# A change to a kernel

A Trainium2 kernel in raw Bass for eight cores. Each change is traced through the code before it is run; then its result is given, and at the end why.

## The inputs

From the reference program:

~~~python
kernel_name = 'mk_prb_d1_jaxref_1024_f3efc2'
def setup_inputs(seed: int = 0):
    np.random.seed(seed)
    _w = jnp.asarray
    def _L0_attn_setup():
        import jax, jax.numpy as jnp
        import numpy as np
        NUM_HEADS = 16
        DIM = 1024
        HARMONICS = 32
        B, L = (2, 2048)
        def holo_linear(x, basis, phase, amp):
            resonance = jnp.einsum('bli,hi->blh', x, basis)
            w = amp * jnp.cos(phase)
            return jnp.einsum('blh,oh->blo', resonance, w)
        key = jax.random.key(seed)
        ks = jax.random.split(key, 13)
        two_pi = 2.0 * np.pi
        def make_proj(k0, k1):
            basis = jax.random.normal(k0, (HARMONICS, DIM), dtype=jnp.float32)
            basis = basis / jnp.linalg.norm(basis, axis=1, keepdims=True)
            phase = jax.random.normal(k1, (DIM, HARMONICS), dtype=jnp.float32) * two_pi
            amp = jnp.ones((DIM, HARMONICS), dtype=jnp.float32) / HARMONICS
            return (basis, phase, amp)
        x = jax.random.normal(ks[0], (B, L, DIM), dtype=jnp.float32)
        bq, pq, aq = make_proj(ks[1], ks[2])
        bk, pk, ak = make_proj(ks[3], ks[4])
        bv, pv, av = make_proj(ks[5], ks[6])
        bo, po, ao = make_proj(ks[7], ks[8])
        return {'x': x, 'basis_q': bq, 'phase_q': pq, 'amp_q': aq, 'basis_k': bk, 'phase_k': pk, 'amp_k': ak, 'basis_v': bv, 'phase_v': pv, 'amp_v': av, 'basis_o': bo, 'phase_o': po, 'amp_o': ao}
    _L0_attn_in = _L0_attn_setup()
    def _L0_ffn_setup():
        import jax, jax.numpy as jnp
        import numpy as np
        B, S, D = (1, 2048, 1024)
        E, K, F = (8, 2, 1408)
        NS = 2
        SCALE = 2.5
        def _swiglu_mlp(x, wg, wu, wd):
            return jax.nn.silu(x @ wg) * (x @ wu) @ wd
        key = jax.random.key(seed)
        ks = jax.random.split(key, 8)
        s = 0.02
        return {'hidden_states': jax.random.normal(ks[0], (B, S, D), jnp.float32), 'gate_w': jax.random.normal(ks[1], (E, D), jnp.float32) * s, 'w_gate': jax.random.normal(ks[2], (E, D, F), jnp.float32) * s, 'w_up': jax.random.normal(ks[3], (E, D, F), jnp.float32) * s, 'w_down': jax.random.normal(ks[4], (E, F, D), jnp.float32) * s, 'sw_gate': jax.random.normal(ks[5], (D, F * NS), jnp.float32) * s, 'sw_up': jax.random.normal(ks[6], (D, F * NS), jnp.float32) * s, 'sw_down': jax.random.normal(ks[7], (F * NS, D), jnp.float32) * s}
    _L0_ffn_in = _L0_ffn_setup()
    _d = {
        "L0_attn_x": _L0_attn_in["x"],
        "L0_attn_basis_q": _L0_attn_in["basis_q"],
        "L0_attn_phase_q": _L0_attn_in["phase_q"],
        "L0_attn_amp_q": _L0_attn_in["amp_q"],
        "L0_attn_basis_k": _L0_attn_in["basis_k"],
        "L0_attn_phase_k": _L0_attn_in["phase_k"],
        "L0_attn_amp_k": _L0_attn_in["amp_k"],
        "L0_attn_basis_v": _L0_attn_in["basis_v"],
        "L0_attn_phase_v": _L0_attn_in["phase_v"],
        "L0_attn_amp_v": _L0_attn_in["amp_v"],
        "L0_attn_basis_o": _L0_attn_in["basis_o"],
        "L0_attn_phase_o": _L0_attn_in["phase_o"],
        "L0_attn_amp_o": _L0_attn_in["amp_o"],
        "L0_ffn_gate_w": _L0_ffn_in["gate_w"],
        "L0_ffn_w_gate": _L0_ffn_in["w_gate"],
        "L0_ffn_w_up": _L0_ffn_in["w_up"],
        "L0_ffn_w_down": _L0_ffn_in["w_down"],
        "L0_ffn_sw_gate": _L0_ffn_in["sw_gate"],
        "L0_ffn_sw_up": _L0_ffn_in["sw_up"],
        "L0_ffn_sw_down": _L0_ffn_in["sw_down"],
    }
    _x0 = _d["L0_attn_x"]
    _d["L0_attn_x"] = jax.random.normal(jax.random.fold_in(jax.random.key(seed), 1), (8, 2048, 1024), dtype=_x0.dtype)
    del _x0
    return _d
~~~

## The kernel

This version passes the check below. Parts that the changes do not touch are left out, as marked.

~~~python
import numpy as np
from contextlib import ExitStack
import concourse.bass as bass
import concourse.mybir as mybir
from concourse.bass_utils import run_bass_kernel_spmd
F32 = mybir.dt.float32
BF16 = mybir.dt.bfloat16
I32 = mybir.dt.int32
U32 = mybir.dt.uint32
AF = mybir.ActivationFunctionType
ALU = mybir.AluOpType
AX = mybir.AxisListType.X
T = 2048
D = 1024
NC8 = 8
NT = 16
NTG = 4
HARM = 32
E = 8
FE = 1408
NFM = 11
NFS = 22
BIG = 100.0
EPS_LN = 1e-5
TWO_PI = 6.283185307179586
HALF_PI = 1.5707963267948966
INV_2PI = 1.0 / TWO_PI
PI_LO = 3.1415925
MAIN_T = 8
OV = 4
OV_T = 4
NTILE = E * MAIN_T + OV * OV_T
NUNIT = E + OV
XN = 8
YN = 4
SKIP = 1048576.0
NSTEP = 256
NGRP = 11
PX_STEP = 24
OH_STEP = 40
def tiles_of(u):
    return MAIN_T if u < E else OV_T
def tile0(u):
    return u * MAIN_T if u < E else E * MAIN_T + (u - E) * OV_T
def blocks_of(u):
    return 2 if u < E else 1
def block0(u):
    return 2 * u if u < E else 2 * E + (u - E)
def spread(items, first, last, into):
    n = len(items)
    for k, it in enumerate(items):
        into[first + (k * (last - first)) // n].append(it)
def fill_plan():
    plan = [[] for _ in range(NSTEP + 1)]
    def gu(half):
        out = []
        for c in range(NFS):
            for tg in (2 * half, 2 * half + 1):
                out += [("G", c, tg), ("U", c, tg)]
        return out
    def down(tg):
        return [("D", tg * 4 + tt, d, part) for tt in range(4) for d in range(2)
                for part in range(3)]
    spread(gu(0), 1, 110, plan)
# ... lines 65 to 69 left out
    for qb in range(3):
        put = False
        for s in range(64 * (qb + 1) + 5, NSTEP):
            for k, it in enumerate(plan[s]):
                if not put and (it[0] != "D" or it[2] == 0 or it[3] == 0):
                    plan[s].insert(k, ("R", qb))
                    put = True
                    break
            if put:
                break
    plan[NSTEP] = down(3)
    plan[NSTEP].insert(2, ("R", 3))
    return plan
class Marks:
    def __init__(self):
        self.at = {}
    def __getitem__(self, key):
        return self.at.get(key, 1)
class Count:
    def __init__(self, marks, name):
        self.n = 0
        self.marks = marks
        self.name = name
    def up(self, *event):
        self.n += 1
        if event:
            self.marks.at[(self.name,) + event] = self.n
        return self.n
def build_once(M):
    nc = bass.Bass("TRN2", target_bir_lowering=False)
    x_h = nc.dram_tensor("x", [T, D], F32, kind="ExternalInput")
    basis = {p: nc.dram_tensor(f"basis_{p}", [HARM, D], F32, kind="ExternalInput")
             for p in "qkvo"}
    phase = {p: nc.dram_tensor(f"phase_{p}", [D, HARM], F32, kind="ExternalInput")
             for p in "qkvo"}
    amp = {p: nc.dram_tensor(f"amp_{p}", [D, HARM], F32, kind="ExternalInput")
           for p in "qkvo"}
    gate_w_h = nc.dram_tensor("gate_w", [E, D], F32, kind="ExternalInput")
    w_gate_h = nc.dram_tensor("w_gate", [E, D, FE], F32, kind="ExternalInput")
    w_up_h = nc.dram_tensor("w_up", [E, D, FE], F32, kind="ExternalInput")
    w_down_h = nc.dram_tensor("w_down", [E, FE, D], F32, kind="ExternalInput")
    sw_gate_h = nc.dram_tensor("sw_gate", [D, 2 * FE], F32, kind="ExternalInput")
    sw_up_h = nc.dram_tensor("sw_up", [D, 2 * FE], F32, kind="ExternalInput")
    sw_down_h = nc.dram_tensor("sw_down", [2 * FE, D], F32, kind="ExternalInput")
    out_h = nc.dram_tensor("out", [T, D], F32, kind="ExternalOutput")
    xn_h = nc.dram_tensor("xn", [T, D], BF16, kind="Internal")
    kept = [nc.dram_tensor(f"kept_{n}", [OV * 128, NC8 * FE], BF16, kind="Internal") for n in "gud"]
    base = (nc.sbuf_base + 31) // 32 * 32
    def at(name, shape, dtype, offset):
        return nc.alloc_sbuf_tensor_at(name, shape, dtype, offset=base + offset)
    K0 = 204800
    ident_bf = at("ident_bf", [128, 128], BF16, K0)
    ident_f = at("ident_f", [128, 128], F32, K0 + 256)
    wTo = at("wTo", [128, D], BF16, K0 + 768)
    Cpad = at("Cpad", [128, 4 * 128], BF16, K0 + 2816)
    rv = at("rv", [128, NT * HARM], BF16, K0 + 3840)
    ones32 = at("ones32", [128, 32], BF16, K0 + 4864)
    bias = at("bias", [128, 1], F32, K0 + 4928)
    lg_all = at("lg_all", [128, 128], F32, K0 + 4960)
    zeros = at("zeros", [128, 352], BF16, K0 + 7072)
    idxG = at("idxG", [128, NTILE], I32, K0 + 5472)
    wsl = at("wsl", [128, NTILE], F32, K0 + 6112)
    idxWG = at("idxWG", [128, OV], I32, K0 + 6432)
    idxO = at("idxO", [128, E], I32, K0 + 6464)
    nblk = at("nblk", [128, 2 * E + OV], I32, K0 + 6656)
    ntil = at("ntil", [128, NTILE], I32, K0 + 6752)
    xnT = at("xnT", [128, NC8 * T], BF16, 0)
    gring = [at(f"gring{b}", [128, 2 * NC8 * 256], BF16, 32768 + 8192 * b) for b in range(3)]
    rk4 = at("rk4", [128, T], BF16, 57344)
    rq = at("rq", [HARM, T], BF16, 65536)
    U = at("U", [128, 4 * 512], BF16, 61440)
    A = [at(f"A{qb}", [128, 4 * 512], BF16, 69632 + 4096 * qb) for qb in range(NTG)]
# ... lines 142 to 183 left out
    R_ = {n: at("r_" + n, [128, 128], F32, Q0 + 512 * k) for k, n in enumerate(r_names)}
    Q1 = Q0 + 512 * len(r_names)
    c16 = ("m1", "m2", "z", "a", "rw", "w1", "w2", "r1", "r2", "b1", "b2", "t1", "t2", "s1", "s2",
           "wb1", "wb2", "wc1", "wc2")
    C16 = {n: at("c_" + n, [128, 16], F32, Q1 + 64 * k) for k, n in enumerate(c16)}
    Q2 = Q1 + 64 * len(c16)
    i16 = [at(f"i16_{k}", [128, 16], I32, Q2 + 64 * k) for k in range(2)]
# ... lines 191 to 193 left out
    e8 = ("n", "ov", "vo", "bo", "t", "e8")
    E8 = {n: at("e_" + n, [128, 8], F32, Q4 + 32 * k) for k, n in enumerate(e8)}
    Q5 = Q4 + 32 * len(e8)
    v32 = ("ind", "t", "u", "vi")
    V32 = {n: at("v_" + n, [128, OV * E], F32, Q5 + 128 * k) for k, n in enumerate(v32)}
    Q6 = Q5 + 128 * len(v32)
    v4 = ("any", "ev", "mv", "t")
    V4 = {n: at("v4_" + n, [128, OV], F32, Q6 + 32 * k) for k, n in enumerate(v4)}
    Q7 = Q6 + 32 * len(v4)
    iotaP = at("iotaP", [128, 1], F32, Q7)
    lop1 = at("lop1", [128, 1], F32, Q7 + 32)
    nf = at("nf", [128, 2 * E + OV], F32, Q7 + 448)
    tf = at("tf", [128, NTILE], F32, Q7 + 544)
    tq = at("tq", [128, NTILE], F32, Q7 + 864)
    tq2 = at("tq2", [128, NTILE], F32, Q7 + 1184)
    iotaT = at("iotaT", [128, NTILE], F32, Q7 + 1504)
    Q8 = Q7 + 1824
    mb = at("mb", [128, 128], BF16, Q8)
    low = at("low", [128, 128], BF16, Q8 + 256)
    ones128 = at("ones128", [128, 128], BF16, Q8 + 512)
    OHb = [at(f"OHb{k}", [128, 128], BF16, Q8 + 768 + 256 * k) for k in range(4)]
    V = [at(f"V{k}", [128, 5 * NTILE], BF16, Q8 + 1792 + 800 * k) for k in range(4)]
    accT = at("accT", [128, 5 * NTILE], F32, Q8 + 4992)
    wG = [at(f"wG{b}", [128, NC8 * FE], BF16, 81920 * b) for b in range(2)]
    wU = [at(f"wU{b}", [128, NC8 * FE], BF16, 81920 * b + 22528) for b in range(2)]
    y = at("y", [128, YN * D], F32, 45056)
    sg = [at(f"sg{b}", [128, 512], BF16, 61440 + 1024 * b) for b in range(2)]
    xg = at("xg", [128, XN * D], BF16, 65536)
    wD = at("wD", [128, NFM * D], BF16, 126976)
    xT = [at(f"xT{b}", [128, NC8 * 1024], BF16, 149504 + 16384 * b) for b in range(2)]
    hT = at("hT", [128, NFM * 1024], BF16, 182272)
    def xTu(u):
        return xT[u % 2]
    s0 = ExitStack()
    q_hi = [s0.enter_context(nc.psum_tensor(f"q_hi{b}", [128, 1024], BF16)) for b in range(2)]
    q_lo = s0.enter_context(nc.psum_tensor("q_lo", [128, 1024], BF16))
    q_lg = s0.enter_context(nc.psum_tensor("q_lg", [128, 512], F32))
    q_rq = s0.enter_context(nc.psum_tensor("q_rq", [128, 512], F32))
    q_rk = s0.enter_context(nc.psum_tensor("q_rk", [128, 512], F32))
    q_A = [s0.enter_context(nc.psum_tensor(f"q_A{b}", [128, 512], F32)) for b in range(2)]
    s0.close()
    s1 = ExitStack()
    p_sc = s1.enter_context(nc.psum_tensor("p_sc", [128, 2048], F32))
    p_pv = s1.enter_context(nc.psum_tensor("p_pv", [128, 512], F32))
    p_sm = s1.enter_context(nc.psum_tensor("p_sm", [128, 512], F32))
    p_f = [s1.enter_context(nc.psum_tensor(f"p_f{b}", [128, 512], F32)) for b in range(2)]
# ... lines 240 to 244 left out
    plan = fill_plan()
    flat = [(s, it) for s in range(NSTEP + 1) for it in plan[s]]
    def bank_of(it):
        return {"G": 0, "U": 1, "R": 1, "PX": 0, "OH": 1}[it[0]] if it[0] != "D" else it[2]
    before = {}
    held = [None, None]
    for s, it in flat:
        b = bank_of(it)
        before[it] = held[b]
# ... lines 254 to 256 left out
    def v3(t_):
        return t_.ap().rearrange("p (i e) -> p i e", e=8)
    def b3(t_):
        return bass.AP(t_, 0, [[16, 128], [1, 16], [0, 8]])
    def e3(t_):
        return bass.AP(t_, 0, [[8, 128], [0, 16], [1, 8]])
    with ExitStack() as st_sem:
        def sem(name):
            return st_sem.enter_context(nc.semaphore(name))
        pe_done = sem("pe_done")
        vec_done = sem("vec_done")
        act_done = sem("act_done")
        pool_done = sem("pool_done")
# ... lines 270 to 276 left out
        out_sent = [sem(f"out_sent{b}") for b in range(2)]
        wgu_in = [sem(f"wgu_in{b}") for b in range(2)]
        wd_in = sem("wd_in")
        gu_kept = [sem(f"gu_kept{b}") for b in range(2)]
        d_kept = sem("d_kept")
        kept_clear = sem("kept_clear")
        xg_in = [sem(f"xg_in{b}") for b in range(XN)]
        y_in = [sem(f"y_in{b}") for b in range(YN)]
        y_sent = [sem(f"y_sent{b}") for b in range(YN)]
        def sync(e):
            for i in range(NT):
# ... lines 288 to 290 left out
                e.dma_start(x_t[i % 4][:, :], x_h[i * 128:(i + 1) * 128, :]
                            ).then_inc(x_in[i % 4], 16)
                if i >= 3:
                    j = i - 3
                    e.wait_ge(act_done, M["act", "hi", j])
                    e.dma_start(xn_h[j * 128:(j + 1) * 128, :], hi_t[j % 2][:, :]
                                ).then_inc(xn_sent[j % 2], 16)
            for j in range(NT - 3, NT):
                e.wait_ge(act_done, M["act", "hi", j])
                e.dma_start(xn_h[j * 128:(j + 1) * 128, :], hi_t[j % 2][:, :]
                            ).then_inc(xn_sent[j % 2], 16)
            e.wait_ge(vec_done, M["vec", "const"])
            for n, h in enumerate(kept):
                for q in range(OV):
                    e.wait_ge(pe_done, M["pe", "sc", 8 * (n * OV + q)])
                    e.dma_start(h[q * 128:(q + 1) * 128, :].rearrange("p (c j) -> p c j", j=352),
                                bass.AP(zeros, 0, [[352, 128], [0, NC8 * FE // 352], [1, 352]])
                                ).then_inc(kept_clear, 16)
            for i in range(2):
                e.dma_start(xo[i][:, :], x_h[i * 128:(i + 1) * 128, :]).then_inc(xo_in[i], 16)
            for i in range(NT):
                b = i % 2
                e.wait_ge(vec_done, M["vec", "evac", ("D", i, 1, 2)])
                e.dma_start(out_h[i * 128:(i + 1) * 128, :], xo[b][:, :]
                            ).then_inc(out_sent[b], 16)
                if i + 2 < NT:
                    e.wait_ge(out_sent[b], 16 * (i // 2 + 1))
                    e.dma_start(xo[b][:, :], x_h[(i + 2) * 128:(i + 3) * 128, :]
                                ).then_inc(xo_in[b], 16)
            for b in range(YN):
                e.wait_ge(y_sent[b], 16 * NTILE // YN)
        def gpsimd(g):
            C = Count(M, "pool")
            last_row = g.alloc_register("last_row")
            g.reg_mov(last_row, T - 1)
            last_kept = g.alloc_register("last_kept")
            g.reg_mov(last_kept, OV * 128 - 1)
            C.up("iota2d")
            g.iota(iota2d[:, :], [[1, 128]], channel_multiplier=-1,
                   allow_small_or_imprecise_dtypes=True).then_inc(pool_done, 1)
            for k, p in enumerate("qkvo"):
                g.dma_start(bas_bf[:, k * D:(k + 1) * D], basis[p][:, :]).then_inc(basis_in, 16)
            g.dma_start(gw_f[:, :], gate_w_h[:, :]).then_inc(basis_in, 16)
            def load_group(k):
                c0 = (k % NGRP) * 256
                b = k % 3
                for m, w in enumerate((sw_gate_h, sw_up_h)):
                    g.dma_start(gring[b][:, m * 2048:(m + 1) * 2048].rearrange(
                        "p (k f) -> p k f", k=NC8),
                        w[:, c0:c0 + 256].rearrange("(k p) f -> p k f", p=128)
                    ).then_inc(gu_in[b], 16)
# ... lines 342 to 360 left out
            for name, tile, pat, mult, first in (
# ... lines 362 to 365 left out
                    ("e8", E8["e8"][:, :], [[MAIN_T, 8]], 0, 0),
                    ("vi", V32["vi"].ap().rearrange("p (v e) -> p v e", e=8), [[1, OV], [0, 8]],
                     0, 0),
                    ("iotaT", iotaT[:, 0:E * MAIN_T].rearrange("p (e t) -> p e t", t=MAIN_T),
                     [[0, E], [128, MAIN_T]], 0, 0),
                    ("iotaT2", iotaT[:, E * MAIN_T:NTILE].rearrange("p (e t) -> p e t", t=OV_T),
                     [[0, OV], [128, OV_T]], 0, 0)):
                C.up("route_consts")
                g.iota(tile, pat, base=first, channel_multiplier=mult,
                       allow_small_or_imprecise_dtypes=True).then_inc(pool_done, 1)
            for k in range(3, 2 * NGRP):
                kk = k - 3
                half, c = kk // NGRP, (kk % NGRP) * 2 + 1
                g.wait_ge(pe_done, M["pe", "item", ("U", c, 2 * half + 1)])
                load_group(k)
                if k == 10:
                    g.wait_ge(vec_done, M["vec", "tables"])
                    g.wait_ge(pe_done, M["pe", "item", ("OH", NT - 1)])
                    for q in range(2):
                        g.dma_start(
                            Dw[:, q * 11 * D:(q + 1) * 11 * D].rearrange("p (c d) -> p c d", c=11),
                            sw_down_h[q * FE:(q + 1) * FE, :].rearrange("(c p) d -> p c d", p=128)
                        ).then_inc(dw_in, 16)
            def load_w(u, m):
                b = u % 2
                w, h = ((wG, w_gate_h), (wU, w_up_h))[m]
                if u < E:
                    g.dma_start(w[b][:, :], h[u].rearrange("(p c) f -> p (c f)", c=NC8)
                                ).then_inc(wgu_in[b], 16)
                else:
                    g.indirect_dma_start(
                        w[b][:, :], None, kept[m][:, :],
                        bass.IndirectOffsetOnAxis(ap=idxWG[:, u - E:u - E + 1].bitcast(U32), axis=0),
                        bounds_check=last_kept, oob_is_err=False).then_inc(wgu_in[b], 16)
            def load_d(u):
                if u < E:
                    g.dma_start(wD[:, :].rearrange("p (c d) -> p c d", c=NFM),
                                w_down_h[u].rearrange("(c p) d -> p c d", p=128)
                                ).then_inc(wd_in, 16)
                else:
                    g.indirect_dma_start(
                        wD[:, :], None, kept[2][:, :],
                        bass.IndirectOffsetOnAxis(ap=idxWG[:, u - E:u - E + 1].bitcast(U32),
                                                  axis=0),
                        bounds_check=last_kept, oob_is_err=False).then_inc(wd_in, 16)
            def keep(u):
                b = u % 2
                where = bass.IndirectOffsetOnAxis(ap=idxO[:, u:u + 1].bitcast(U32), axis=0)
                g.wait_ge(wgu_in[b], 32 * (u // 2 + 1))
                g.wait_ge(kept_clear, 16 * 3 * OV)
                for w, h in ((wG, kept[0]), (wU, kept[1])):
                    g.indirect_dma_start(h[:, :], where, w[b][:, :], None,
                                         bounds_check=last_kept, oob_is_err=False
                                         ).then_inc(gu_kept[b], 16)
                g.wait_ge(wd_in, 16 * (u + 1))
                g.indirect_dma_start(kept[2][:, :], where, wD[:, :], None,
                                     bounds_check=last_kept, oob_is_err=False).then_inc(d_kept, 16)
            def gathers(u):
                for t in range(tiles_of(u)):
                    a = tile0(u) + t
                    if a >= XN:
                        g.wait_ge(pe_done, M["pe", "xT", a - XN])
                    g.indirect_dma_start(
                        xg[:, (a % XN) * D:(a % XN + 1) * D], None, xn_h[:, :],
                        bass.IndirectOffsetOnAxis(ap=idxG[:, a:a + 1].bitcast(U32), axis=0),
                        bounds_check=last_row, oob_is_err=False).then_inc(xg_in[a % XN], 16)
            def rows_out(a):
                g.indirect_dma_start(
                    y[:, (a % YN) * D:(a % YN + 1) * D], None, out_h[:, :],
                    bass.IndirectOffsetOnAxis(ap=idxG[:, a:a + 1].bitcast(U32), axis=0),
                    bounds_check=last_row, oob_is_err=False).then_inc(y_in[a % YN], 16)
            g.wait_ge(pe_done, M["pe", "sc", 191])
            C.up("xg_clear")
            g.memset(xg[:, :], 0.0).then_inc(pool_done, 1)
            g.wait_ge(pool_done, M["pool", "xg_clear"])
            g.wait_ge(xn_sent[0], 16 * NT // 2)
            g.wait_ge(xn_sent[1], 16 * NT // 2)
            gathers(0)
            g.wait_ge(pe_done, M["pe", "item", ("U", NFS - 1, 3)])
            load_w(0, 0)
            load_w(0, 1)
            g.wait_ge(pe_done, M["pe", "sc", NSTEP - 1])
            C.up("y_clear")
            g.memset(y[:, :], 0.0).then_inc(pool_done, 1)
            gathers(1)
            g.wait_ge(pe_done, M["pe", "merged"])
            for u in range(NUNIT):
                if u:
                    g.wait_ge(pe_done, M["pe", "down", u - 1])
                    if u < E + 1:
                        g.wait_ge(d_kept, 16 * u)
                load_d(u)
                if u + 1 < NUNIT:
                    if u:
                        g.wait_ge(pe_done, M["pe", "gu", u - 1])
                        if u < E + 1:
                            g.wait_ge(gu_kept[(u - 1) % 2], 32 * ((u - 1) // 2 + 1))
                    if u == E - 1:
                        keep(u)
                        g.wait_ge(gu_kept[0], 32 * E // 2)
                        g.wait_ge(gu_kept[1], 32 * E // 2)
                    load_w(u + 1, 0)
                if u == 0:
                    g.wait_ge(pool_done, M["pool", "y_clear"])
                    g.wait_ge(out_sent[0], 16 * NT // 2)
                    g.wait_ge(out_sent[1], 16 * NT // 2)
                else:
                    for b in range(YN):
                        g.wait_ge(y_sent[b], 16 * tile0(u) // YN)
                for t in range(YN):
                    rows_out(tile0(u) + t)
                if u + 1 < NUNIT:
                    load_w(u + 1, 1)
                if u + 2 < NUNIT:
                    gathers(u + 2)
                if u < E - 1:
                    keep(u)
                for t in range(tiles_of(u)):
                    a = tile0(u) + t
                    g.wait_ge(vec_done, M["vec", "y", a])
                    g.indirect_dma_start(
                        out_h[:, :],
                        bass.IndirectOffsetOnAxis(ap=idxG[:, a:a + 1].bitcast(U32), axis=0),
                        y[:, (a % YN) * D:(a % YN + 1) * D], None,
                        bounds_check=last_row, oob_is_err=False).then_inc(y_sent[a % YN], 16)
                    if 2 <= t and t + 2 < tiles_of(u):
                        g.wait_ge(y_sent[(a + 2) % YN], 16 * ((a + 2) // YN))
                        rows_out(a + 2)
        def vector(v):
            C = Count(M, "vec")
            def own():
                if C.n:
                    v.wait_ge(vec_done, C.n)
            v.wait_ge(pool_done, M["pool", "iota2d"])
            C.up()
            v.tensor_single_scalar(ident_bf[:], iota2d[:], 0.0, ALU.is_equal).then_inc(vec_done, 1)
            C.up()
            v.tensor_single_scalar(ident_f[:], iota2d[:], 0.0, ALU.is_equal).then_inc(vec_done, 1)
            C.up()
            v.memset(onesrow[:], 1.0).then_inc(vec_done, 1)
# ... lines 506 to 509 left out
            C.up()
            v.memset(zeros[:], 0.0).then_inc(vec_done, 1)
            C.up()
            v.memset(epsln[:], EPS_LN).then_inc(vec_done, 1)
# ... lines 514 to 529 left out
            v.tensor_copy(bask4.ap().rearrange("p (c r h) -> p c r h", c=NC8, r=4),
                          bass.AP(q_hi[0], 256, [[1024, 128], [32, 8], [0, 4], [1, 32]])
                          ).then_inc(vec_done, 1)
            C.up()
# ... lines 534 to 556 left out
            def norms(i):
                b = i % 2
                v.wait_ge(act_done, M["act", "sqrt", i])
                if i >= 2:
                    v.wait_ge(act_done, M["act", "hi", i - 2])
                    v.wait_ge(pool_done, M["pool", "xf", i - 2])
                C.up()
                v.reciprocal(rs_t[b][:, :], sd_t[b][:, :]).then_inc(vec_done, 1)
                own()
                C.up("stat", i)
                v.scalar_tensor_tensor(nm_t[b][:, :], mv_t[b][:, 0:1], -1.0, rs_t[b][:, :],
                                       ALU.mult, ALU.mult).then_inc(vec_done, 1)
# ... lines 569 to 689 left out
            def routing():
# ... lines 691 to 711 left out
                for m, mk in (("m1", mk1), ("m2", mk2)):
# ... lines 713 to 723 left out
                    C.up()
                    v.tensor_reduce(c["a"][:], v3(eq), AX, ALU.min).then_inc(vec_done, 1)
                    yield
                    own()
# ... lines 728 to 760 left out
                for k, (m, w) in enumerate((("m1", "w1"), ("m2", "w2"))):
# ... lines 762 to 779 left out
                    C.up()
                    v.tensor_copy(c["wc1" if k == 0 else "wc2"][:], c["t1"][:]).then_inc(vec_done, 1)
                    C.up()
                    v.tensor_copy(c["wb1" if k == 0 else "wb2"][:], wbf[3 * k + 1][:]
# ... lines 784 to 787 left out
                yield PX_STEP
                v.wait_ge(pe_done, M["pe", "item", ("PX",)])
                own()
                C.up()
# ... lines 792 to 884 left out
                for i in range(NT):
                    if i:
                        v.wait_ge(pe_done, M["pe", "item", ("OH", i - 1)])
                        own()
                        C.up("evac", ("OH", i - 1))
# ... lines 890 to 894 left out
                    for k in range(2):
                        b_, s_, w_ = ("b1", "s1", "w1") if k == 0 else ("b2", "s2", "w2")
                        o = (2 * i + k) % 4
                        if i >= 2:
                            v.wait_ge(pe_done, M["pe", "item", ("OH", i - 2)])
                        if k == 0:
                            own()
# ... lines 902 to 912 left out
                    yield OH_STEP + 3 * i
                v.wait_ge(pe_done, M["pe", "item", ("OH", NT - 1)])
                own()
                C.up("evac", ("OH", NT - 1))
                v.tensor_tensor(accT[:], accT[:], p_f[1][:, 0:400], ALU.add).then_inc(vec_done, 1)
                yield
                N = NTILE
# ... lines 920 to 961 left out
                def over_v(t_):
                    return bass.AP(t_, 0, [[8, 128], [0, OV], [1, 8]])
# ... lines 964 to 1048 left out
            def evac(it):
                if it[0] in ("PX", "OH"):
                    return
                v.wait_ge(pe_done, M["pe", "item", it])
                if it[0] == "G":
                    _, c, tg = it
# ... lines 1055 to 1059 left out
                elif it[0] == "U":
# ... lines 1061 to 1067 left out
                    if c == 0 and tg >= 2:
                        v.wait_ge(pe_done, M["pe", "item", ("D", (tg - 2) * 4 + 3, 1, 2)])
                    C.up("evac", it)
                    v.scalar_tensor_tensor(hS[tg % 2][:, c * 512:(c + 1) * 512], silu_t[:], 0.5,
# ... lines 1072 to 1084 left out
            def head_group(q):
                gq = q % 4
                v.wait_ge(pe_done, M["pe", "pv", q * 16 + 15])
                if gq == 0 and q:
                    v.wait_ge(pe_done, M["pe", "item", ("R", q // 4 - 1)])
                own()
                C.up()
# ... lines 1092 to 1095 left out
                for h in range(3):
                    own()
                    C.up()
                    v.reciprocal(sum_t[:, h * 176:min(h * 176 + 176, 512)],
                                 sum_t[:, h * 176:min(h * 176 + 176, 512)]).then_inc(vec_done, 1)
                    yield
                own()
# ... lines 1103 to 1120 left out
            for u in range(NUNIT):
                for cf in range(NFM):
                    for blk in range(blocks_of(u)):
# ... lines 1124 to 1126 left out
                        if k == 0:
                            v.wait_ge(pe_done, M["pe", "down", u - 1] if u else M["pe", "merged"])
                            if u == 0:
                                for b in range(2):
# ... lines 1131 to 1136 left out
                for t in range(tiles_of(u)):
                    a = tile0(u) + t
                    v.wait_ge(y_in[a % YN], 16 * (a // YN + 1))
                    for d in range(2):
                        v.wait_ge(pe_done, M["pe", "dn", a, d])
# ... lines 1142 to 1145 left out
        def scalar(s):
            C = Count(M, "act")
            def own():
                if C.n:
                    s.wait_ge(act_done, C.n)
# ... lines 1151 to 1180 left out
            def root(i):
                s.wait_ge(vec_done, M["vec", "aggr", i])
                if i >= 2:
                    s.wait_ge(vec_done, M["vec", "stat", i - 2])
                C.up("sqrt", i)
                s.activation(sd_t[i % 2][:, :], mv_t[i % 2][:, 1:2], AF.Sqrt, bias=epsln[:]
                             ).then_inc(act_done, 1)
# ... lines 1188 to 1213 left out
            for st in range(NSTEP):
                s.wait_ge(pe_done, M["pe", "sc", st])
                if st >= 2:
                    s.wait_ge(pe_done, M["pe", "pv", st - 2])
# ... lines 1218 to 1220 left out
                for it in plan[st]:
                    if it[0] == "G":
                        _, c, tg = it
                        s.wait_ge(pe_done, M["pe", "item", it])
                        if tanh_before is not None:
                            s.wait_ge(vec_done, M["vec", "evac", tanh_before])
# ... lines 1227 to 1247 left out
        def rows_T(s, C, u, t):
            a = tile0(u) + t
            s.wait_ge(pe_done, M["pe", "xT", a])
            if t == 0 and u >= 2:
                s.wait_ge(pe_done, M["pe", "gu", u - 2])
            C.up("xT", a)
            s.activation(xTu(u).ap().rearrange("p (c t) -> p c t", c=NC8)[:, :, t * 128:(t + 1) * 128],
                         p_dn[t % 2].bitcast(BF16).rearrange(
                             "p (c t) -> p c t", c=NC8), AF.Copy).then_inc(act_done, 1)
        def tensor(t):
            C = Count(M, "pe")
# ... lines 1259 to 1275 left out
            def logits(i):
# ... lines 1277 to 1290 left out
                if i % 4 == 3:
# ... lines 1292 to 1309 left out
                    for gq in range(4):
                        if gq >= 2:
                            t.wait_ge(act_done, M["act", "A", tg, 0]) if gq == 2 else \
                                t.wait_ge(vec_done, M["vec", "A", tg, 1])
                        elif tg:
                            t.wait_ge(act_done, M["act", "A", tg - 1, 2]) if gq == 0 else \
                                t.wait_ge(vec_done, M["vec", "A", tg - 1, 3])
                        C.up("A", tg, gq)
# ... lines 1318 to 1375 left out
            M.at["pe", "prologue"] = C.n
            def item(it):
                if before[it] is not None and not (it[0] == "D" and it[3]):
                    t.wait_ge(vec_done, M["vec", "evac", before[it]])
# ... lines 1380 to 1426 left out
            def scores(st):
                qb, gq, kc = st // 64, (st // 16) % 4, st % 16
                if st:
                    t.wait_ge(act_done, M["act", "exp", st - 1])
                for j in range(4):
                    mm = t.matmul(p_sc[:, j * 512:(j + 1) * 512],
                                  rk4[32 * j:32 * j + 32, kc * 128:(kc + 1) * 128],
                                  A[qb][32 * j:32 * j + 32, gq * 512:(gq + 1) * 512],
                                  start=True, stop=True, tile_position=(32 * j, 0))
                C.up("sc", st)
                mm.then_inc(pe_done, 1)
# ... lines 1438 to 1468 left out
            def transposes(a, u, tt):
                t.wait_ge(xg_in[a % XN], 16 * (a // XN + 1))
                if tt >= 2:
                    t.wait_ge(act_done, M["act", "xT", a - 2])
                else:
                    if u >= 2:
                        last = tile0(u - 2) + tiles_of(u - 2) - 1
                        t.wait_ge(vec_done, M["vec", "y", last])
                    elif u == 1:
                        t.wait_ge(act_done, M["act", "xT", tile0(0) + tiles_of(0) - 2 + tt])
                    else:
                        for k in fill_end:
                            t.wait_ge(vec_done, M["vec", "evac", k])
# ... lines 1482 to 1488 left out
                mm.then_inc(pe_done, 1)
            for tt in range(tiles_of(0)):
                transposes(tile0(0) + tt, 0, tt)
            for u in range(NUNIT):
                b = u % 2
                for blk in range(blocks_of(u)):
                    col = block0(u) + blk
                    t.reg_load(ncol, nblk[0:1, col:col + 1])
                    t.move_shape([sh_blk[blk]],
                                 [[(one, ncol), (one, one), (one, one), (one, one)]])
                for cf in range(NFM):
                    for blk in range(blocks_of(u)):
                        k = cf * blocks_of(u) + blk
                        pb = p_gu[k % 3]
                        if k == 0:
                            t.wait_ge(wgu_in[b], 32 * (u // 2 + 1))
                            t.wait_ge(act_done, M["act", "xT", tile0(u) + tiles_of(u) - 1])
                        if k >= 3:
                            t.wait_ge(vec_done, M["vec", "h", u, k - 3])
                        elif u:
                            a = tile0(u - 1) + (3, 2, 7 if u <= E else 1)[k]
                            t.wait_ge(vec_done, M["vec", "y", a])
                        for m, w in enumerate((wG, wU)):
                            for c in range(NC8):
                                x0 = c * 1024 + blk * 512
                                mm = t.matmul(
                                    pb[m].shape_from_register(sh_blk[blk]),
                                    w[b][:, c * FE + cf * 128: c * FE + cf * 128 + 128],
                                    xTu(u)[:, x0:x0 + 512].shape_from_register(sh_blk[blk]),
                                    start=(c == 0), stop=(c == NC8 - 1))
                            C.up("gate" if m == 0 else "up", u, k)
                            mm.then_inc(pe_done, 1)
                    if u + 1 < NUNIT and 3 <= cf and cf - 3 < tiles_of(u + 1):
                        transposes(tile0(u + 1) + cf - 3, u + 1, cf - 3)
                M.at["pe", "gu", u] = C.n
                t.wait_ge(wd_in, 16 * (u + 1))
                for tt in range(tiles_of(u)):
                    a = tile0(u) + tt
                    t.reg_load(ncol, ntil[0:1, a:a + 1])
                    t.move_shape([sh_til], [[(one, ncol), (one, one), (one, one), (one, one)]])
                    blk = tt // 4
                    if tt % 4 == 0:
                        t.wait_ge(vec_done, M["vec", "h", u, (NFM - 1) * blocks_of(u) + blk])
                    if tt == 0:
                        if u + 1 < NUNIT:
                            t.wait_ge(act_done, M["act", "xT",
                                                  tile0(u + 1) + tiles_of(u + 1) - 1])
                    for d in range(2):
                        if tt >= 4:
                            prev = a - 4 if tt < 6 else a - 2
                            if d == 0:
                                t.wait_ge(vec_done, M["vec", "y", prev])
                        elif d == 0 and tt:
                            t.wait_ge(vec_done, M["vec", "h", u, blocks_of(u) * NFM - 1])
                        for c in range(NFM):
                            mm = t.matmul(
                                dn_bank[tt][d].shape_from_register(sh_til),
                                hT[:, c * 1024 + tt * 128: c * 1024 + tt * 128 + 128],
                                wD[:, c * D + d * 512: c * D + d * 512 + 512
                                      ].shape_from_register(sh_til),
                                start=(c == 0), stop=(c == NFM - 1))
                        C.up("dn", a, d)
                        mm.then_inc(pe_done, 1)
# ... lines 1552 to 1559 left out
def build_nc():
    marks = Marks()
    build_once(marks)
    nc = build_once(marks)
    mybir.codegen_inst_isa_subclasses(nc)
    return nc
_NC_CACHE = None
def kernel(**inputs):
    global _NC_CACHE
    if _NC_CACHE is None:
        _NC_CACHE = build_nc()
# ... lines 1571 to 1592 left out
~~~

## The check

Each version is built for the chip and then run in the instruction-level simulator with its race detector on. The run must end, and the outputs must be finite and agree with the reference within bounds. A version can fail by a data race, a semaphore race, a deadlock, NaN or inf, wrong values, a read of memory that it has not written, or a refusal by the build. The simulator fills memory that was never written with NaN and refuses most reads of bytes that still belong to an earlier tile.

## Change 1, to the kernel above

~~~diff
--- before.py
+++ after.py
@@ -32,7 +32,7 @@
 NTILE = E * MAIN_T + OV * OV_T
 NUNIT = E + OV
 XN = 8
-YN = 4
+YN = 5
 SKIP = 1048576.0
 NSTEP = 256
 NGRP = 11
@@ -113,7 +113,8 @@
     sw_down_h = nc.dram_tensor("sw_down", [2 * FE, D], F32, kind="ExternalInput")
     out_h = nc.dram_tensor("out", [T, D], F32, kind="ExternalOutput")
     xn_h = nc.dram_tensor("xn", [T, D], BF16, kind="Internal")
-    kept = [nc.dram_tensor(f"kept_{n}", [OV * 128, NC8 * FE], BF16, kind="Internal") for n in "gud"]
+    kept_gu = nc.dram_tensor("kept_gu", [OV * 128, 2 * NC8 * FE], BF16, kind="Internal")
+    kept_d = nc.dram_tensor("kept_d", [OV * 128, NFM * D], BF16, kind="Internal")
     base = (nc.sbuf_base + 31) // 32 * 32
     def at(name, shape, dtype, offset):
         return nc.alloc_sbuf_tensor_at(name, shape, dtype, offset=base + offset)
@@ -214,14 +215,15 @@
     OHb = [at(f"OHb{k}", [128, 128], BF16, Q8 + 768 + 256 * k) for k in range(4)]
     V = [at(f"V{k}", [128, 5 * NTILE], BF16, Q8 + 1792 + 800 * k) for k in range(4)]
     accT = at("accT", [128, 5 * NTILE], F32, Q8 + 4992)
-    wG = [at(f"wG{b}", [128, NC8 * FE], BF16, 81920 * b) for b in range(2)]
-    wU = [at(f"wU{b}", [128, NC8 * FE], BF16, 81920 * b + 22528) for b in range(2)]
+    wGU = [at(f"wGU{b}", [128, 2 * NC8 * FE], BF16, 81920 * b) for b in range(2)]
     y = at("y", [128, YN * D], F32, 45056)
-    sg = [at(f"sg{b}", [128, 512], BF16, 61440 + 1024 * b) for b in range(2)]
+    sg = [at(f"sg{b}", [128, 512], BF16, K0 + 768 + 1024 * b) for b in range(2)]
     xg = at("xg", [128, XN * D], BF16, 65536)
     wD = at("wD", [128, NFM * D], BF16, 126976)
     xT = [at(f"xT{b}", [128, NC8 * 1024], BF16, 149504 + 16384 * b) for b in range(2)]
     hT = at("hT", [128, NFM * 1024], BF16, 182272)
+    def gu_count(u):
+        return 32 * (u // 2 + 1) if u < E else 16 * E + 16 * ((u - E) // 2 + 1)
     def xTu(u):
         return xT[u % 2]
     s0 = ExitStack()
@@ -300,12 +302,13 @@
                 e.dma_start(xn_h[j * 128:(j + 1) * 128, :], hi_t[j % 2][:, :]
                             ).then_inc(xn_sent[j % 2], 16)
             e.wait_ge(vec_done, M["vec", "const"])
-            for n, h in enumerate(kept):
+            for n, (h, w) in enumerate(((kept_gu, 0), (kept_gu, NC8 * FE), (kept_d, 0))):
                 for q in range(OV):
                     e.wait_ge(pe_done, M["pe", "sc", 8 * (n * OV + q)])
-                    e.dma_start(h[q * 128:(q + 1) * 128, :].rearrange("p (c j) -> p c j", j=352),
-                                bass.AP(zeros, 0, [[352, 128], [0, NC8 * FE // 352], [1, 352]])
-                                ).then_inc(kept_clear, 16)
+                    e.dma_start(h[q * 128:(q + 1) * 128, w:w + NC8 * FE].rearrange(
+                        "p (c j) -> p c j", j=352),
+                        bass.AP(zeros, 0, [[352, 128], [0, NC8 * FE // 352], [1, 352]])
+                    ).then_inc(kept_clear, 16)
             for i in range(2):
                 e.dma_start(xo[i][:, :], x_h[i * 128:(i + 1) * 128, :]).then_inc(xo_in[i], 16)
             for i in range(NT):
@@ -388,13 +391,14 @@
                         ).then_inc(dw_in, 16)
             def load_w(u, m):
                 b = u % 2
-                w, h = ((wG, w_gate_h), (wU, w_up_h))[m]
+                n = NC8 * FE
                 if u < E:
-                    g.dma_start(w[b][:, :], h[u].rearrange("(p c) f -> p (c f)", c=NC8)
+                    g.dma_start(wGU[b][:, m * n:(m + 1) * n],
+                                (w_gate_h, w_up_h)[m][u].rearrange("(p c) f -> p (c f)", c=NC8)
                                 ).then_inc(wgu_in[b], 16)
-                else:
+                elif m == 0:
                     g.indirect_dma_start(
-                        w[b][:, :], None, kept[m][:, :],
+                        wGU[b][:, :], None, kept_gu[:, :],
                         bass.IndirectOffsetOnAxis(ap=idxWG[:, u - E:u - E + 1].bitcast(U32), axis=0),
                         bounds_check=last_kept, oob_is_err=False).then_inc(wgu_in[b], 16)
             def load_d(u):
@@ -404,21 +408,20 @@
                                 ).then_inc(wd_in, 16)
                 else:
                     g.indirect_dma_start(
-                        wD[:, :], None, kept[2][:, :],
+                        wD[:, :], None, kept_d[:, :],
                         bass.IndirectOffsetOnAxis(ap=idxWG[:, u - E:u - E + 1].bitcast(U32),
                                                   axis=0),
                         bounds_check=last_kept, oob_is_err=False).then_inc(wd_in, 16)
             def keep(u):
                 b = u % 2
                 where = bass.IndirectOffsetOnAxis(ap=idxO[:, u:u + 1].bitcast(U32), axis=0)
-                g.wait_ge(wgu_in[b], 32 * (u // 2 + 1))
+                g.wait_ge(wgu_in[b], gu_count(u))
                 g.wait_ge(kept_clear, 16 * 3 * OV)
-                for w, h in ((wG, kept[0]), (wU, kept[1])):
-                    g.indirect_dma_start(h[:, :], where, w[b][:, :], None,
-                                         bounds_check=last_kept, oob_is_err=False
-                                         ).then_inc(gu_kept[b], 16)
+                g.indirect_dma_start(kept_gu[:, :], where, wGU[b][:, :], None,
+                                     bounds_check=last_kept, oob_is_err=False
+                                     ).then_inc(gu_kept[b], 16)
                 g.wait_ge(wd_in, 16 * (u + 1))
-                g.indirect_dma_start(kept[2][:, :], where, wD[:, :], None,
+                g.indirect_dma_start(kept_d[:, :], where, wD[:, :], None,
                                      bounds_check=last_kept, oob_is_err=False).then_inc(d_kept, 16)
             def gathers(u):
                 for t in range(tiles_of(u)):
@@ -444,7 +447,7 @@
             g.wait_ge(pe_done, M["pe", "item", ("U", NFS - 1, 3)])
             load_w(0, 0)
             load_w(0, 1)
-            g.wait_ge(pe_done, M["pe", "sc", NSTEP - 1])
+            g.wait_ge(pe_done, M["pe", "item", ("R", 3)])
             C.up("y_clear")
             g.memset(y[:, :], 0.0).then_inc(pool_done, 1)
             gathers(1)
@@ -459,11 +462,11 @@
                     if u:
                         g.wait_ge(pe_done, M["pe", "gu", u - 1])
                         if u < E + 1:
-                            g.wait_ge(gu_kept[(u - 1) % 2], 32 * ((u - 1) // 2 + 1))
+                            g.wait_ge(gu_kept[(u - 1) % 2], 16 * ((u - 1) // 2 + 1))
                     if u == E - 1:
                         keep(u)
-                        g.wait_ge(gu_kept[0], 32 * E // 2)
-                        g.wait_ge(gu_kept[1], 32 * E // 2)
+                        g.wait_ge(gu_kept[0], 16 * E // 2)
+                        g.wait_ge(gu_kept[1], 16 * E // 2)
                     load_w(u + 1, 0)
                 if u == 0:
                     g.wait_ge(pool_done, M["pool", "y_clear"])
@@ -471,13 +474,15 @@
                     g.wait_ge(out_sent[1], 16 * NT // 2)
                 else:
                     for b in range(YN):
-                        g.wait_ge(y_sent[b], 16 * tile0(u) // YN)
-                for t in range(YN):
+                        g.wait_ge(y_sent[b], 16 * ((tile0(u) + YN - 1 - b) // YN))
+                for t in range(min(YN, tiles_of(u))):
                     rows_out(tile0(u) + t)
                 if u + 1 < NUNIT:
                     load_w(u + 1, 1)
-                if u + 2 < NUNIT:
+                if u + 2 < NUNIT and u != E:
                     gathers(u + 2)
+                if u == E - 1:
+                    gathers(E + 2)
                 if u < E - 1:
                     keep(u)
                 for t in range(tiles_of(u)):
@@ -488,9 +493,10 @@
                         bass.IndirectOffsetOnAxis(ap=idxG[:, a:a + 1].bitcast(U32), axis=0),
                         y[:, (a % YN) * D:(a % YN + 1) * D], None,
                         bounds_check=last_row, oob_is_err=False).then_inc(y_sent[a % YN], 16)
-                    if 2 <= t and t + 2 < tiles_of(u):
-                        g.wait_ge(y_sent[(a + 2) % YN], 16 * ((a + 2) // YN))
-                        rows_out(a + 2)
+                    n = a + YN - 2
+                    if 2 <= t and t + YN - 2 < tiles_of(u):
+                        g.wait_ge(y_sent[n % YN], 16 * (n // YN))
+                        rows_out(n)
         def vector(v):
             C = Count(M, "vec")
             def own():
@@ -1501,19 +1507,20 @@
                         k = cf * blocks_of(u) + blk
                         pb = p_gu[k % 3]
                         if k == 0:
-                            t.wait_ge(wgu_in[b], 32 * (u // 2 + 1))
+                            t.wait_ge(wgu_in[b], gu_count(u))
                             t.wait_ge(act_done, M["act", "xT", tile0(u) + tiles_of(u) - 1])
                         if k >= 3:
                             t.wait_ge(vec_done, M["vec", "h", u, k - 3])
                         elif u:
                             a = tile0(u - 1) + (3, 2, 7 if u <= E else 1)[k]
                             t.wait_ge(vec_done, M["vec", "y", a])
-                        for m, w in enumerate((wG, wU)):
+                        for m in range(2):
                             for c in range(NC8):
                                 x0 = c * 1024 + blk * 512
                                 mm = t.matmul(
                                     pb[m].shape_from_register(sh_blk[blk]),
-                                    w[b][:, c * FE + cf * 128: c * FE + cf * 128 + 128],
+                                    wGU[b][:, (m * NC8 + c) * FE + cf * 128:
+                                           (m * NC8 + c) * FE + cf * 128 + 128],
                                     xTu(u)[:, x0:x0 + 512].shape_from_register(sh_blk[blk]),
                                     start=(c == 0), stop=(c == NC8 - 1))
                             C.up("gate" if m == 0 else "up", u, k)
~~~

### Trace

1. Hunks in order.
- `YN` 4 to 5: `y` width, the `y_in`/`y_sent` lists, every `a % YN`.
- DRAM: `kept` becomes `kept_gu` [512, 22528] and `kept_d` [512, 11264].
- SBUF: `wG`/`wU` join as `wGU`; `sg` moves to `K0 + 768`; `gu_count` is new.
- `sync`: clears the two kept tensors in three column ranges.
- `load_w`, `load_d`, `keep`: new names; one gather and one scatter for gate and up together.
- `y_clear` waits for item `("R", 3)` instead of score 255.
- `gu_kept` thresholds fall from 32 to 16 per unit.
- `y_sent` wait per unit, first `rows_out` trips, the move of `gathers(E + 2)`, and the prefetch `n = a + YN - 2`.
- `tensor`: `gu_count(u)` wait and the `wGU` weight slice.

2. Addresses. `y` is 5·1024·4 = 20480 bytes from 45056, ending at 65536, where `xg` starts. `wGU0` is 22528·2 = 45056 bytes from 0, ending where `y` starts. `wGU1` runs 81920 to 126976, where `wD` starts. `m = 1` begins at byte 22528, which is the old `wU` address. `sg` takes K0+768 to K0+2816, exactly `wTo` (1024 bf16 = 2048 bytes); `Cpad` follows untouched. All within existing space.

3. Is the new part of `y`, 61440 to 65536, free at the memset? `U` (4·512·2 = 4096 bytes) lies exactly there. `head_group` waits for `M["pe", "item", ("R", q // 4 - 1)]` before it starts a new query block, so the R items on TensorE are what release `U`. The new wait `g.wait_ge(pe_done, M["pe", "item", ("R", 3)])` follows the last of them. R 3 is in `plan[NSTEP]`, and TensorE finishes matmuls in program order, so the old guarantee for `rk4` (last scores) still depends only on score 255 preceding R 3. `scores` and `item` issue order around step 256 is partly left out, but R 3 needs the last head group, which needs PV 255, which needs scores 255. That closes it for `rk4` as well. The old `sg` no longer lies in this range.

4. Is `wTo` dead when `sg` is first written? Its readers and the `sg` writer are in left-out lines. `sg` holds an activation of an expert gate product, and the gate matmul follows every fill item on TensorE; the Trainium skill says matmuls start and complete in program order. A wait on that gate's `pe_done` count therefore covers any earlier matmul that read `wTo`. The vector loop also waits for `M["pe", "merged"]` at u = 0. Nothing printed reads `wTo` afterwards.

5. `wgu_in` counts. For u < 8 each unit adds 16 twice, so u = 0 waits 32, u = 6 waits 128, u = 7 waits 128 on the other semaphore. From u = 8 one gather adds 16: u = 8 and 9 wait 128+16 = 144, u = 10 and 11 wait 160. `load_w(u, 1)` issues nothing for u ≥ 8, through `elif m == 0`. The counts match.

6. Does the one gather overwrite the up half too early? It is issued at the place of `load_w(u + 1, 0)`, before the old up load. The guard there is `M["pe", "gu", u - 1]`, the count after the last up matmul of the unit that used this buffer. At u = 7 `keep(7)` then waits `gu_kept` to 16·8//2 = 64 on both semaphores: four keeps per parity, 16 each. So `wGU0` is neither being read by TensorE nor by a scatter. For u = 1 to 8 the wait is 16·((u−1)//2+1): u = 1 gives 16, u = 8 gives 64, matching one scatter per keep. For u = 9 and 10 only `gu` is needed, since overflow units are not kept.

7. Kept contents. The three clears write columns 0–11263 and 11264–22527 of `kept_gu` and 0–11263 of `kept_d`, each for four row blocks; 12 DMAs of 16 give 192 = `16 * 3 * OV`, which `keep` awaits. 11264/352 = 32, an even split. Indices are rows, since `last_kept` = 511, and both row counts remain 512; the index arithmetic is left out, but the axis-0 meaning does not depend on width. Each kept row goes gate first, up second, in the same layout as `wGU`. A row of 45056 bytes stays below 64 KiB. `kept_d` is 11·1024 = 11264 wide, equal to `wD`.

8. Matmul slice: m = 0, c = 0, cf = 0 reads 0–127; m = 1, c = 0 starts at 8·1408 = 11264; the last ends at 15·1408+1408 = 22528. In bounds, and the loaded half is the right one.

9. `y` ring at u = 0: `rows_out` 0–4 into slots 0–4. At t = 2, 3, 4 (t+3 < 8) n = 5, 6, 7, waiting `y_sent[0]`, `[1]`, `[2]` ≥ 16: scatters of tiles 0, 1, 2, already issued. At u = 1, tile0 = 8: thresholds 16·((12−b)//5) are 32, 32, 32, 16, 16; tiles 0–7 put two in slots 0–2 and one in 3–4. `rows_out` 8–12 use slots 3, 4, 0, 1, 2, then 13–15. At t = 2, n = 13 waits `y_sent[3]` ≥ 32: tiles 3 and 8. Correct. At u = 8, tile0 = 64: 16·((68−b)//5) gives 208 for b = 0–3 and 192 for b = 4; tiles 0–63 put 13 in slots 0–3 and 12 in slot 4. Then min(5, 4) = 4 tiles, and t+3 < 4 never meets t ≥ 2. Final `sync` wait is 16·80//5 = 256, 16 tiles per slot.

10. Could a `y_sent` or `y_in` wait be met by a different DMA? Each slot has at most one gather or scatter in flight: `rows_out(a+5)` follows the full `y_sent` of tile a, and the scatter follows `vec y`, which follows `y_in[a % YN] ≥ 16·(a//YN+1)`. That closes it. In `out_h`, a prefetch inside a unit may pass scatters of the same unit; those tiles carry distinct token rows of one expert, and between units every scatter is awaited before the first `rows_out`.

11. Order at u = 7: `gathers(9)` then `gathers(10)`. Tiles 72–75 wait for `xT` of 64–67, transposed in unit 7's gate phase at cf 3–6. Is there a cycle? Unit 7's weights and tiles 64–67 were issued in iteration 6; those transposes wait for `vec y` of tile 55, whose `rows_out` was also in iteration 6; unit 8's weight load precedes, waiting for `down` 6, `gu` 6 and keeps. Nothing in that prefix needs unit 7's scatters. At u = 8 the call is skipped, and at u = 9 tiles 76–79 wait for 68–71. Each tile is gathered once, and `xg_in` counts of 16·(a//8+1) stay in order.

12. Unwritten data: the memset clears all five `y` slots, and `wait_ge(pool_done, M["pool", "y_clear"])` precedes the first `rows_out`. Rows skipped by bounds keep finite values; the `wGU` buffers were fully loaded by earlier experts before any indirect gather.

13. No fault is found. The riskiest new access is the memset of `y` over `U`, closed by the `("R", 3)` wait; next is `sg` over `wTo`, which rests on TensorE order and partly on left-out readers. The forecast is a pass.

Verdict before the run: it passes the check (chance of passing: 86 in 100).

### Result

The version passed the check. It also gave the right result on a Trainium2 chip.

## Why change 1 passed

A near version failed with a data race:

~~~text
RaceCondition: Single-core race (core 0)
WRITE(U_64) without proper synchronization with prior op WRITE(y_196) which is Pool instruction #108, but this WRITE is only synchronized with Pool instructions through #56.
Prior Instruction I-417 :  PL Memset out=[dt.float32@y_196_set:[[5120, 128], [1, 5120]]] mode=Const constant=0  update:S[pool_done]++1
Current Instruction I-3010 : DVE TensorCopy out=[dt.bfloat16@U_64_set+1536:[[2048, 128], [1, 512]]] in=[dt.float32@p_pv_set:[[512, 128], [1, 512]]]  update:S[vec_done]++1
~~~

From that version to this one:

~~~diff
--- before.py
+++ after.py
@@ -448,5 +448,5 @@
             load_w(0, 0)
             load_w(0, 1)
-            g.wait_ge(pe_done, M["pe", "sc", NSTEP - 1])
+            g.wait_ge(pe_done, M["pe", "item", ("R", 3)])
             C.up("y_clear")
             g.memset(y[:, :], 0.0).then_inc(pool_done, 1)
~~~

The easiest place to break is the memset of `y`. With `YN = 5` it covers 5·1024·4 = 20480 bytes from 45056, so it ends at 65536 and takes in `U`, 4096 bytes from 61440. With `YN = 4` it ended at 61440, and a wait for the last scores, `M["pe", "sc", NSTEP - 1]`, never had to protect `U`.

The last scores are not the last use of `U`. `head_group` first waits for `M["pe", "pv", q * 16 + 15]`, then VectorE fills `U`. The near version kept the score wait, and its message names the pair: Pool memset I-417 of `y` and VectorE TensorCopy I-3010, which writes `U` from `p_pv` at +1536, the fourth 512-column part. That it is the last query block is likely, not printed.

The passing version waits for `("R", 3)`. `head_group` waits for `("R", q // 4 - 1)` before a new query block rewrites `U`, so R is the item that releases it. The item wait lies in a left-out part, but the run shows that it also covers the VectorE writes. The rule comes from the code and the message: a memset over shared bytes must follow their last writer and reader.

The trace in hindsight. The forecast was right. Step 3 decided it: it found `U` in the new part of `y` and closed the place with the `("R", 3)` wait, which is the only differing line of the near version. The counts of steps 5, 6, 9 and 11 recompute as written. Step 4 rested on left-out readers of `wTo` and a left-out writer of `sg`, step 3 on left-out issue order, and step 10's claim of distinct rows on left-out routing. The simulator run settles those doubts for the detector; the chip run gave the right result as well.

To carry over. When a ring in shared SBUF grows, list the tensors under the added bytes and check that the clearing memset waits for the last writer and reader of each, not only for those under the old bytes.
